# A change to a kernel

A Trainium2 kernel in raw Bass. Each change is traced through the code before it is run; then its result is given, and at the end why.

## The inputs

From the reference program:

~~~python
kernel_name = 'mk_seq_preln_d1_jaxref_r8_11cc29'
~~~

The reference program's inputs, by name, type and shape:

~~~text
L0_attn_x: float32 [4, 256, 512]
L0_attn_in_proj_w: float32 [18560, 512]
L0_attn_conv_w: float32 [10240, 1, 4]
L0_attn_conv_b: float32 [10240]
L0_attn_dt_bias: float32 [128]
L0_attn_A_log: float32 [128]
L0_attn_D: float32 [128]
L0_attn_norm_w: float32 [8192]
L0_attn_out_proj_w: float32 [512, 8192]
L0_ffn_w1: float32 [1792, 512]
L0_ffn_w1_scale: float32 [14, 4]
L0_ffn_w3: float32 [1792, 512]
L0_ffn_w3_scale: float32 [14, 4]
L0_ffn_w2: float32 [512, 1792]
L0_ffn_w2_scale: float32 [4, 14]
~~~

## The kernel

This version passes the check below. Parts that the changes do not touch are left out, as marked.

~~~python
from contextlib import ExitStack
import concourse.bass as bass
from concourse import mybir
F32 = mybir.dt.float32
F32R = mybir.dt.float32r
BF16 = mybir.dt.bfloat16
ALU = mybir.AluOpType
ACT = mybir.ActivationFunctionType
AX = mybir.AxisListType.X
P = 128
B, S, HID = 4, 256, 512
H, HD, N, G, K = 128, 64, 128, 8, 4
INTER = H * HD
TOK = B * S
HALF = TOK // 2
TT = TOK // P
KD = HID // P
TILES = INTER // P
TPG = TILES // G
PAR = K + 3
FF = 1792
FC = 256
NFC = FF // FC
# ... lines 24 to 31 stand in the diff
    def at(self, g, j, n):
        return g * (TPG * self.step + self.win) + j * self.step + (self.start + n)
    def window(self, g, n):
        return g * (TPG * self.step + self.win) + (TPG * self.step + self.start + n)
def over_tiles(eng, step, window):
    with eng.Fori(0, G - 1) as g:
        with eng.Fori(0, TPG // 2) as p:
# ... lines 39 to 41 left out
    with eng.Fori(0, TPG // 2 - 1) as p:
        step(G - 1, 2 * p, 0, True, True)
        step(G - 1, 2 * p + 1, 1, True, True)
    step(G - 1, TPG - 2, 0, True, False)
    step(G - 1, TPG - 1, 1, False, False)
    window(G - 1, False)
def over_chunks(eng, chunk):
    with eng.Fori(0, NFC // 2) as p:
        chunk(2 * p, 0, True)
        chunk(2 * p + 1, 1, True)
# ... lines 52 to 58 stand in the diff
        def sem(name):
            return ctx.enter_context(nc.semaphore(name))
        xhi = sb("xhi", [P, KD, TOK], F32R)
        xlo = sb("xlo", [P, KD, TOK], F32R)
        gated = sb("gated", [P, TPG, TOK])
        resid = sb("resid", [P, TT, HID])
        wo_hi = sb("wo_hi", [P, TPG, HID], F32R)
        wo_lo = sb("wo_lo", [P, TPG, HID], F32R)
        wo_raw = sb("wo_raw", [P, HID])
        w_raw = sb("w_raw", [P, 2, HID])
        w_hi = sb("w_hi", [P, 2, 2, HID], F32R)
        w_lo = sb("w_lo", [P, 2, 2, HID], F32R)
        g_hi = sb("g_hi", [P, 2, 4, P], F32R)
        g_lo = sb("g_lo", [P, 2, 4, P], F32R)
        v = sb("v", [P, 2, HALF])
        hs = sb("hs", [P, 2, TOK])
        gate = sb("gate", [P, 2, TOK])
        xdt = sb("xdt", [P, TT, P])
# ... lines 77 to 84 stand in the diff
        dt = sb("dt", [P, TT, H])
        ident = sb("ident", [P, P])
        upto = sb("upto", [P, P])
        ones = sb("ones", [P, 1])
        par_sb = sb("par_sb", [P, TILES, PAR])
        parbc_sb = sb("parbc_sb", [P, G, 2, K + 1])
        stats = sb("stats", [P, 2, 6])
        mv = sb("mv", [P, TT, 2])
        rstd = sb("rstd", [P, TT])
        minus_half = sb("minus_half", [P, TT])
        rg = sb("rg", [P, TT])
        qs = sb("qs", [P, 2, 4])
        qr = sb("qr", [P, 2, 4])
        flat = gated[:, :, :].rearrange("p a f -> p (a f)")
        xn = flat[:, 0:2 * HID].rearrange("p (a f) -> p a f", a=2)
        pre = [flat[:, i * TOK:(i + 1) * TOK] for i in range(TPG)]
        dtv, dte, dtu, dtl, dtq, dta = pre[1:7]
# ... lines 102 to 111 stand in the diff
        s1_sb, s3_sb, s2_sb = [xdt[:, i, 0:NFC * 8].rearrange("p (c n k) -> p c n k", c=NFC, n=2) for i in range(3)]
        six = [wo_hi[:, 2 * i:2 * i + 2, :].rearrange("p a f -> p (a f)") for i in range(4)] + \
              [wo_lo[:, 2 * i:2 * i + 2, :].rearrange("p a f -> p (a f)") for i in range(4)] + \
              [w_hi[:, i, :, :].rearrange("p a f -> p (a f)") for i in range(2)] + \
              [w_lo[:, i, :, :].rearrange("p a f -> p (a f)") for i in range(2)]
# ... lines 117 to 120 left out
        def bank(name):
            return ctx.enter_context(nc.psum_tensor(name, [P, HALF], F32))
        proj = [bank("proj0"), bank("proj1")]
        diff = [bank("diff0"), bank("diff1")]
        ybank = [bank("y0"), bank("y1")]
# ... lines 126 to 132 stand in the diff
        s_wdt = sem("wdt_loaded")
        s_ffs = sem("ffn_scales_loaded")
        s_const = sem("consts_made")
        s_wdt_split = sem("wdt_split")
# ... lines 137 to 153 left out
        s_dta = sem("dt_times_a")
        s_cum = sem("cumulative_sums")
        s_cumread = sem("cumulative_sums_read")
        s_part = [sem(f"exact_part{k}") for k in range(3)]
# ... lines 158 to 164 stand in the diff
        ready = Tally(sem("proj_ready"), 8, 4, 4)
        taken = Tally(sem("proj_taken"), 8, 4, 4)
        tap = Tally(sem("tap_done"), 6, 2, 4)
        convs = Tally(sem("conv_inner"), 12, 4, 8)
        tanh = Tally(sem("tanh_done"), 8, 4, 4)
        silu = Tally(sem("silu_done"), 6, 2, 4)
        turned = Tally(sem("hs_transposed"), 0, 2)
        xdts = Tally(sem("xdt_done"), 1, 2)
# ... lines 173 to 181 stand in the diff
        woraw = Tally(sem("wo_raw_loaded"), 0, 16)
        woscaled = Tally(sem("wo_scaled"), 0, 1)
        wohi = Tally(sem("wo_upper"), 0, 1)
        wolo = Tally(sem("wo_lower"), 1, 1)
        varr = Tally(sem("var_ready"), 0, 0, 1)
        rdone = Tally(sem("rms_done"), 0, 0, 2)
        rroot = Tally(sem("rms_root"), 0, 0, 1)
        zeroed = Tally(sem("squares_zeroed"), 1, 0, 1)
        ghi = Tally(sem("g_upper"), 1, 0, 16)
        glo = Tally(sem("g_lower"), 2, 0, 16)
        gused = Tally(sem("g_used"), 2, 0, 16)
        oadded = Tally(sem("out_added"), 2, 0, TT)
        cbr = Tally(sem("cb_ready"), 1, 0, 1)
        cbd = Tally(sem("cb_done"), 3, 0, 3)
# ... lines 196 to 210 left out
        def halves(t, h):
            return t[:, h * HALF:(h + 1) * HALF]
# ... lines 213 to 215 left out
        def _(sp):
            for t in range(TT):
                sp.dma_start(resid[:, t, :], x[t * P:(t + 1) * P, :]).then_inc(s_x[t], 16)
                if t == 1:
                    sp.dma_start(wdt_raw, wdt).then_inc(s_wdt, 16)
                    sp.dma_start(bias_bc, dt_bias.partition_broadcast(P)).then_inc(s_par, 16)
                    sp.dma_start(nega_bc, a_log.partition_broadcast(P)).then_inc(s_par, 16)
            sp.dma_start(par_sb[:, :, :], par).then_inc(s_par, 16)
            sp.dma_start(parbc_sb[:, :, :, :], parbc).then_inc(s_par, 16)
            def load_pair(n, before):
                for i in range(2):
                    if before is not None:
                        sp.wait_ge(split.sem, before + (i - 1))
# ... lines 229 to 260 stand in the diff
            over_tiles(sp, step, window)
            sp.wait_ge(yready.sem, yready.window(G - 1, 0))
            sp.wait_ge(mdone.sem, mdone.window(G - 1, 0))
            def load_ffn(c, first):
                for w, src in enumerate((w1, w3, w2)):
                    if not first:
                        sp.wait_ge(f_hid, 3 * c + w - 2)
                        sp.wait_ge(f_lod, 3 * c + w - 2)
                    sp.dma_start(f_raw[w], src[c, :, :]).then_inc(f_ld[w], 16)
            sp.dma_start(s1_sb[:, :, :, :], s1.partition_broadcast(P)).then_inc(s_ffs, 16)
            sp.dma_start(s3_sb[:, :, :, :], s3.partition_broadcast(P)).then_inc(s_ffs, 16)
            sp.dma_start(s2_sb[:, :, :, :], s2.partition_broadcast(P)).then_inc(s_ffs, 16)
            load_ffn(0, True)
            with sp.Fori(1, NFC) as c:
                load_ffn(c, False)
            for t in range(TT):
                sp.wait_ge(f_acc, TT * (NFC - 1) + t + 3)
                sp.dma_start(out[t * P:(t + 1) * P, :], resid[:, t, :]).then_inc(s_out, 16)
            sp.wait_ge(s_out, 16 * TT)
        @block.gpsimd
        def _(pool):
            e = nc.gpsimd
            pool.sem_inc(gdone.sem, 2)
            pool.sem_inc(sacc.sem, 2)
            pool.sem_inc(glo.sem, 2)
            pool.sem_inc(wolo.sem, 1)
            e.memset(ident[:, :], 0.0).then_inc(s_const, 1)
            e.memset(upto[:, :], 1.0).then_inc(s_const, 1)
            e.memset(after, 1.0).then_inc(s_const, 1)
            e.memset(minus_half[:, :], -0.5).then_inc(s_const, 1)
            pool.wait_ge(s_const, 4)
            e.affine_select(out=ident[:, :], in_=ident[:, :], compare_op=ALU.not_equal, fill=1.0,
                            base=0, pattern=[[-1, P]], channel_multiplier=1).then_inc(s_const, 1)
            e.affine_select(out=upto[:, :], in_=upto[:, :], compare_op=ALU.is_ge, fill=0.0,
                            base=0, pattern=[[1, P]], channel_multiplier=-1).then_inc(s_const, 1)
            e.affine_select(out=after, in_=after, compare_op=ALU.is_gt, fill=0.0,
                            base=0, pattern=[[-1, P]], channel_multiplier=1).then_inc(s_const, 1)
            def roots(n, at, first, count):
                pool.wait_ge(n["var"], at)
                cols = slice(first, first + count)
# ... lines 301 to 315 stand in the diff
            e.tensor_tensor(wo_lo[:, 0, :], wdt_raw, wo_hi[:, 0, :].bitcast(F32), ALU.subtract)\
                .then_inc(s_wdt_split, 1)
            def split_piece(slot, i, parts):
                pool.wait_ge(upper.sem, parts + (i + 1))
                e.tensor_tensor(w_lo[:, slot, i, :], w_raw[:, i, :],
                                w_hi[:, slot, i, :].bitcast(F32), ALU.subtract).then_inc(split.sem, 1)
            def split_pair(slot, parts):
                for i in range(2):
# ... lines 324 to 337 stand in the diff
                    split_pair(par_, split.at(g, j, 0))
                pool.wait_ge(wohi.sem, wohi.at(g, j, 1))
                e.tensor_tensor(wo_lo[:, bass.ds(j, 1), :].rearrange("p a f -> p (a f)"), wo_raw[:, :],
                                wo_hi[:, bass.ds(j, 1), :].rearrange("p a f -> p (a f)").bitcast(F32),
                                ALU.subtract).then_inc(wolo.sem, 1)
# ... lines 343 to 349 stand in the diff
                                    gate[:, par_:par_ + 1, h * HALF:(h + 1) * HALF], ALU.mult)\
                        .then_inc(gdone.sem, 1)
                for h in range(2 if nxt else 0):
                    pool.wait_ge(gdone.sem, gdone.at(g, j, h + 1))
                    pool.wait_ge(sacc.sem, sacc.at(g, j, h - 1))
                    pool.sem_inc(s_held_p)
                    one = gated[:, bass.ds(j, 1), h * HALF:(h + 1) * HALF]
                    e.tensor_tensor(sq[:, h:h + 1, :], one, one, ALU.mult).then_inc(sqs.sem, 1)
                pool.wait_ge(zeroed.sem, zeroed.at(g, 0, 0))
                for h in range(2):
                    pool.wait_ge(sqs.sem, sqs.at(g, j, h + 1))
                    pool.wait_ge(sacc.sem, sacc.at(g, j, h - 1))
                    e.tensor_tensor(halves(sqacc, h), halves(sqacc, h), sq[:, h, :], ALU.add)\
                        .then_inc(sacc.sem, 1)
            def window(g, nxt):
                def lower(i):
# ... lines 366 to 370 left out
                    e.tensor_tensor(g_lo[:, kk, :, :], gated[:, 4 * kk:4 * kk + 4, t * P:(t + 1) * P],
                                    g_hi[:, kk, :, :].bitcast(F32), ALU.subtract).then_inc(glo.sem, 1)
# ... lines 373 to 391 left out
            def dequantise(c, w):
                sc = (s1_sb, s3_sb, s2_sb)[w]
                pool.wait_ge(f_ld[w], 16 * c + 16)
                if w < 2:
                    raw = f_raw[w].rearrange("p (k n f) -> p n k f", k=KD, n=2)
                    scale = sc[:, bass.ds(c, 1), :, :].rearrange("p a n k -> p (a n) k")
                else:
                    raw = f_raw[w].rearrange("p (k n f) -> p k n f", k=2, n=4)
                    scale = sc[:, bass.ds(c, 1), :, :].rearrange("p a k n -> p (a k) n")
                shape = list(raw.shape)
                e.tensor_tensor(raw, raw, scale.unsqueeze(3).broadcast_to(shape), ALU.mult).then_inc(f_deq, 1)
            def ffn_lower(c, par_, w):
                pool.wait_ge(f_hid, 3 * c + w + 1)
                e.tensor_tensor(f_lo[par_][w], f_raw[w], f_hi[par_][w].bitcast(F32),
                                ALU.subtract).then_inc(f_lod, 1)
# ... lines 407 to 415 left out
        def _(act):
            e = nc.scalar
            act.sem_inc(ghi.sem, 1)
# ... lines 419 to 422 left out
            def upper_pair(slot, n):
                for i in range(2):
                    act.wait_ge(s_raw[i], 16 * n + 16)
                    e.copy(w_hi[:, slot, i, :], w_raw[:, i, :]).then_inc(upper.sem, 1)
            act.wait_ge(s_wdt, 16)
            e.copy(wo_hi[:, 0, :], wdt_raw).then_inc(s_wdt_split, 1)
# ... lines 429 to 433 left out
            e.activation(nega_bc, nega_bc, ACT.Exp).then_inc(s_expa, 1)
            for h in range(2):
                act.wait_ge(s_dtp, h + 1)
                e.copy(halves(dt_heads, h), ybank[h][:, :]).then_inc(s_dtc, 1)
            def tap3(h, weights, nready, vfree, banks=proj):
# ... lines 439 to 442 left out
                act.sem_inc(s_held_a)
                e.activation(v[:, h, :], banks[h][:, :], ACT.Identity, bias=weights(K), scale=weights(K - 1))\
                    .then_inc(tap.sem, 1)
# ... lines 446 to 452 left out
            def gate_tanh(dst, h, nready):
                act.wait_ge(ready.sem, nready)
                e.activation(halves(dst, h), proj[h][:, :], ACT.Tanh, scale=0.5).then_inc(tanh.sem, 1)
# ... lines 456 to 459 left out
            e.activation(dte, dtv, ACT.Abs).then_inc(s_abs, 1)
            act.wait_ge(s_abs, 1)
            e.activation(dtq, dte, ACT.Tanh, scale=0.5).then_inc(s_th, 1)
            act.wait_ge(s_th, 1)
            e.activation(dte, dte, ACT.Exp, scale=-1.0).then_inc(s_exp, 1)
# ... lines 465 to 475 left out
                    hs_tanh(bc[:, i, :], h, k0 + 2 * i + h + 1)
            w = bc_weights(0, 0)
            tap3(0, w, 5, 1, bc_banks[0][0])
            tap3(1, w, 6, 2, bc_banks[0][0])
# ... lines 480 to 534 stand in the diff
                act.wait_ge(woraw.sem, woraw.at(g, j, 16))
                act.wait_ge(gused.sem, gused.at(g, 0, 0))
                e.activation(wo_raw[:, :], wo_raw[:, :], ACT.Copy,
                             scale=par_sb[:, bass.ds(TPG * g + j, 1), K + 2:K + 3].rearrange("p a b -> p (a b)"))\
# ... lines 539 to 542 left out
                e.copy(wo_hi[:, bass.ds(j, 1), :].rearrange("p a f -> p (a f)"), wo_raw[:, :])\
                    .then_inc(wohi.sem, 1)
                if not nxt:
                    for h in range(2):
                        act.wait_ge(gdone.sem, gdone.at(g, j, h + 1))
                        act.wait_ge(sacc.sem, sacc.at(g, j, h - 1))
                        e.activation(sq[:, h:h + 1, :], gated[:, bass.ds(j, 1), h * HALF:(h + 1) * HALF],
                                     ACT.Square).then_inc(sqs.sem, 1)
            def window(g, nxt):
                def g_upper(i):
# ... lines 553 to 557 left out
                    e.copy(g_hi[:, kk, :, :], gated[:, 4 * kk:4 * kk + 4, t * P:(t + 1) * P]).then_inc(ghi.sem, 1)
                if nxt:
                    act.wait_ge(yready.sem, yready.window(g, 0))
# ... lines 561 to 577 left out
            def weights_upper(c, par_, w):
                act.wait_ge(f_deq, 3 * c + w + 1)
                e.copy(f_hi[par_][w], f_raw[w]).then_inc(f_hid, 1)
# ... lines 581 to 584 left out
            def tanh_half(c, t):
                act.wait_ge(f_gu, TT * c + t + 1)
                act.wait_ge(f_guf, TT * c + t + 1)
                e.activation(fh[:, t % 2, :], proj[t % 2][:, 0:FC], ACT.Tanh, scale=0.5).then_inc(f_th, 1)
# ... lines 589 to 607 left out
        def _(pe):
# ... lines 609 to 614 left out
            pe.sem_inc(yready.sem, 1)
            pe.sem_inc(gused.sem, 2)
            pe.sem_inc(f_tr, 2)
            pe.sem_inc(f_y, 2)
            def turn_x(n, t, src):
# ... lines 620 to 622 left out
                for k in range(KD):
                    mm = e.transpose(xbank[t % 4][:, k * P:(k + 1) * P], src[:, k * P:(k + 1) * P], ident[:, :])
                mm.then_inc(n["turned"], 1)
            pe.wait_ge(s_const, 7)
# ... lines 627 to 629 left out
            for h in range(2):
                pe.wait_ge(n1["lower"], TT // 2 * (h + 1))
                for k in range(KD):
                    mm = three(ybank[h][:, :], wo_hi[:, 0, k * P:(k + 1) * P], wo_lo[:, 0, k * P:(k + 1) * P],
                               xhi[:, k, h * HALF:(h + 1) * HALF], xlo[:, k, h * HALF:(h + 1) * HALF],
                               k == 0, k == KD - 1)
                mm.then_inc(s_dtp, 1)
            def project(slot, piece, h, nsplit, nfree, banks=proj):
# ... lines 638 to 640 left out
                for k in range(KD):
                    mm = three(banks[h][:, :], w_hi[:, slot, piece, k * P:(k + 1) * P],
# ... lines 643 to 645 left out
                mm.then_inc(ready.sem, 1)
# ... lines 647 to 651 left out
            dt_turned = (trb, misc)
            for h in range(2):
                pe.wait_ge(s_dtc, h + 1)
                for c in range(TT // 2):
                    first = h * HALF + c * P
                    mm = e.transpose(dt_turned[h][:, c * P:(c + 1) * P], dt_heads[:, first:first + P], ident[:, :])
                mm.then_inc(s_dtt, 1)
            for n in range(1, CUM_AFTER + 1):
                first_unit(n)
            pe.wait_ge(s_dta, 1)
            for c in range(TT):
# ... lines 663 to 672 stand in the diff
                pe.wait_ge(silu.sem, nsilu)
                for b in range(B):
                    first, second = 2 * b * P, (2 * b + 1) * P
                    cols = slice(b * P, (b + 1) * P)
                    e.matmul(diff[0][:, cols], bc[:, 0, first:first + P], bc[:, 1, first:first + P], start=True, stop=True)
# ... lines 678 to 684 stand in the diff
                def turn(h):
                    pe.wait_ge(silu.sem, silu.at(g, j, h - 1) if par_ else silu.at(g, j, 0))
                    pe.wait_ge(xdts.sem, xdts.at(g, j, h))
                    for c in range(4):
                        mm = e.transpose(trb[:, c * P:(c + 1) * P],
# ... lines 690 to 745 stand in the diff
                        if n == 2:
                            pe.wait_ge(mdone.sem, mdone.window(g, 0))
                        project(1, n // 2, n % 2, split.window(g, n // 2 - 1), taken.window(g, min(n - 1, 0)),
                                bc_banks[1][n // 2])
                pe.wait_ge(s_const, 14)
                pe.wait_ge(sacc.sem, sacc.window(g, 0))
                for t in range(TT):
                    mm = e.matmul(misc[:, t:t + 1], sqacc[:, t * P:(t + 1) * P], ones[:, :], start=True, stop=True)
                mm.then_inc(varr.sem, 1)
                pe.wait_ge(wolo.sem, wolo.window(g, 0))
                pe.wait_ge(ysum.sem, ysum.window(g, 0))
                for i in range(16):
# ... lines 758 to 761 left out
                    for k in range(4):
                        first, last = kk == 0 and k == 0, kk == 1 and k == 3
# ... lines 764 to 767 left out
                        mm = e.matmul(o, g_lo[:, kk, k, :], wo_hi[:, kt, :], start=False, stop=last)
                    mm.then_inc(gused.sem, 1)
# ... lines 770 to 779 left out
            def gate_up(c, par_, t):
                pe.wait_ge(f_lod, 3 * c + 2)
                pe.wait_ge(f_guf, TT * c + t + 1)
                for w in range(2):
                    for k in range(KD):
                        mm = three(proj[t % 2][:, w * FC:(w + 1) * FC],
# ... lines 786 to 788 left out
                mm.then_inc(f_gu, 1)
            gate_up(0, 0, 0)
            def chunk(c, par_, nxt):
                def down(t):
# ... lines 793 to 795 left out
                    for k in range(2):
                        mm = three(ybank[t % 2][:, :], ht_hi[:, t % 2, k, :], ht_lo[:, t % 2, k, :],
                                   f_hi[par_][2][:, k * HID:(k + 1) * HID], f_lo[par_][2][:, k * HID:(k + 1) * HID],
                                   k == 0, k == 1)
                    mm.then_inc(f_y, 1)
                for t in range(TT):
# ... lines 802 to 809 left out
                    for k in range(2):
                        mm = e.transpose(diff[t % 2][:, k * P:(k + 1) * P], fh[:, 2 + t % 2, k * P:(k + 1) * P], ident[:, :])
                    mm.then_inc(f_tr, 1)
# ... lines 813 to 815 left out
        def _(dve):
            e = nc.vector
            links = [0]
            def link(ins):
# ... lines 820 to 828 stand in the diff
            dve.sem_inc(f_acc, 2)
            def moments(t):
                link(e.bn_stats(stats[:, t % 2, :], resid[:, t, :]))
                e.bn_aggr(mv[:, t, :], stats[:, t % 2, :]).then_inc(s_mv, 1)
            def variances(n, nmv, first, count):
                dve.wait_ge(s_mv, nmv)
                cols = slice(first, first + count)
                e.tensor_scalar(rstd[:, cols], mv[:, cols, 1:2].rearrange("p t a -> p (t a)"), EPS, None, ALU.add)\
                    .then_inc(n["var"], 1)
            def normalise(dst, t):
                return e.tensor_scalar(dst, resid[:, t, :], mv[:, t, 0:1], rstd[:, t:t + 1],
                                       ALU.subtract, ALU.mult)
            def x_lower(n, t):
                dve.wait_ge(n["upper"], t + 1)
                cols = slice(t * P, (t + 1) * P)
                e.tensor_tensor(xlo[:, :, cols], xbank[t % 4][:, :].rearrange("p (k f) -> p k f", k=KD),
                                xhi[:, :, cols].bitcast(F32), ALU.subtract).then_inc(n["lower"], 1)
# ... lines 846 to 861 left out
            e.tensor_scalar(par_sb[:, :, 0:K + 1], par_sb[:, :, 0:K + 1], 0.5, None, ALU.mult).then_inc(s_halved, 1)
            e.tensor_scalar(parbc_sb[:, :, :, :], parbc_sb[:, :, :, :], 0.5, None, ALU.mult).then_inc(s_halved, 1)
            def conv_rest(h, weights, ntap, nconv, between=(), banks=proj):
                dve.wait_ge(tap.sem, ntap)
                dst, src = per_batch(v[:, h, :]), per_batch(banks[h][:, :])
                for d in range(1, K):
                    if d > 1:
                        dve.wait_ge(convs.sem, nconv + (d - 1))
                    e.scalar_tensor_tensor(dst[:, :, d:S], src[:, :, 0:S - d], weights(K - 1 - d),
                                           dst[:, :, d:S], ALU.mult, ALU.add)\
                        .then_inc(taken.sem if d == K - 1 else convs.sem, 1)
                    if d <= len(between):
                        between[d - 1]()
# ... lines 875 to 895 left out
            for h in range(2):
                dve.wait_ge(s_dtt, h + 1)
                e.tensor_tensor(halves(dtv, h).rearrange("p (t f) -> p t f", t=4),
                                dt_turned[h][:, :].rearrange("p (t f) -> p t f", t=4),
                                bias_bc.unsqueeze(1).broadcast_to([P, 4, H]), ALU.add).then_inc(s_dtv, 1)
            conv_rest(1, w, 2, 2)
            dve.wait_ge(s_exp, 1)
            e.tensor_scalar(dtu, dte, 1.0, None, ALU.add).then_inc(s_u, 1)
# ... lines 904 to 907 left out
            link(e.scalar_tensor_tensor(dte, dtu, -1.0, dte, ALU.add, ALU.subtract))
            link(e.scalar_tensor_tensor(dtq, dtq, 1.0, dte, ALU.add, ALU.mult))
            dve.wait_ge(s_ln, 1)
            link(e.scalar_tensor_tensor(dtq, dtq, -0.5, dtl, ALU.mult, ALU.add))
            link(e.scalar_tensor_tensor(dtq, dtv, 0.0, dtq, ALU.max, ALU.add))
            dt_flat = dt[:, :, :].rearrange("p t f -> p (t f)")
            link(e.tensor_scalar(dt_flat, dtq, 100.0, 0.0, ALU.min, ALU.max))
            dve.wait_ge(s_expa, 1)
            e.scalar_tensor_tensor(dta.rearrange("p (t f) -> p t f", t=TT), dt[:, :, :], -1.0,
                                   nega_bc.unsqueeze(1).broadcast_to([P, TT, H]), ALU.mult, ALU.mult)\
                .then_inc(s_dta, 1)
# ... lines 919 to 924 stand in the diff
                for kind, src in enumerate((diff[0], diff[1], misc)):
                    if kind == 1:
                        ins = e.tensor_copy(cb[:, kind, :], src[:, :])
                    else:
                        ins = e.tensor_tensor(cb[:, kind, :].rearrange("p (b f) -> p b f", b=B),
# ... lines 930 to 935 stand in the diff
                def times_dt(h):
# ... lines 937 to 942 stand in the diff
                    e.tensor_tensor(dst, src, scale, ALU.mult).then_inc(xdts.sem, 1)
                def weigh(q):
# ... lines 945 to 978 stand in the diff
                        bc_tile(g + 1, i, tap.window(g, 0), convs.window(g, 0), tanh.window(g, 0),
                                bc_banks[1][i])
                dve.wait_ge(varr.sem, varr.window(g, 1))
                e.tensor_scalar(rg[:, :], misc[:, 0:TT], 1.0 / (4 * TPG * P), EPS, ALU.mult, ALU.add)\
# ... lines 983 to 985 left out
                e.tensor_scalar(rg[:, :], rg[:, :], 0.5, None, ALU.mult).then_inc(rdone.sem, 1)
                dve.wait_ge(rdone.sem, rdone.window(g, 2))
                for t in range(TT):
                    dve.wait_ge(gused.sem, gused.window(g, 2 * t + 2))
                    dve.wait_ge(oadded.sem, oadded.window(g, t - 1))
                    e.scalar_tensor_tensor(resid[:, t, :], ybank[t % 2][:, :], rg[:, t:t + 1], resid[:, t, :],
                                           ALU.mult, ALU.add).then_inc(oadded.sem, 1)
# ... lines 993 to 1015 left out
            def quantise(t, buf, blocks, link):
# ... lines 1017 to 1021 left out
                scale = q.unsqueeze(2).broadcast_to([P, blocks, QB])
# ... lines 1023 to 1044 left out
            def chunk(c, par_, nxt):
                def h_lower(t):
                    dve.wait_ge(f_hth, TT * c + t + 1)
                    e.tensor_tensor(ht_lo[:, t % 2, :, :], diff[t % 2][:, 0:FC].rearrange("p (a f) -> p a f", a=2),
                                    ht_hi[:, t % 2, :, :].bitcast(F32), ALU.subtract).then_inc(f_htl, 1)
                def add_y(t):
                    dve.wait_ge(f_y, TT * c + t + 3)
                    dve.wait_ge(f_acc, TT * c + t + 2)
                    e.tensor_tensor(resid[:, t, :], resid[:, t, :], ybank[t % 2][:, :], ALU.add).then_inc(f_acc, 1)
# ... lines 1054 to 1104 left out
~~~

## The check

Each version is built for the chip and then run in the instruction-level simulator with its race detector on. The run must end, and the outputs must be finite and agree with the reference within bounds. A version can fail by a data race, a semaphore race, a deadlock, NaN or inf, wrong values, a read of memory that it has not written, or a refusal by the build. The simulator fills memory that was never written with NaN and refuses most reads of bytes that still belong to an earlier tile. The race detector takes semaphore waits and drains, with what follows from them, as order. Queue order serves between TensorE's matmuls and transposes, except in the row-tile case below; on another engine it does not order a compute instruction's write after an earlier compute instruction's read, whatever the distance. It also counts as data races, when nothing orders them, two engines on one PSUM bank and 32-partition quadrant, reads included; two matmuls from different row tiles of one tiling mode into one bank and quadrant; and two Pool instructions in which different Q7 cores both read or both write the same 16 partitions, the cores being counted from each operand's start partition. A wait on an engine's compute instruction covers its earlier compute instructions. Most reads of SBUF or PSUM bytes last written under another tensor's name are refused, padding included.

## Change 1, to the kernel above

~~~diff
--- before.py
+++ after.py
@@ -24,8 +24,7 @@
 QB = 128
 FP8_MAX = 448.0
 EPS = 1e-5
-UNITS = 6
-SLOT = [0, 1, 2, 3, 0, 1]
+UNITS = 4
 class Tally:
     def __init__(self, sem, start, step, window=0):
         self.sem, self.start, self.step, self.win = sem, start, step, window
@@ -52,7 +51,7 @@
     chunk(NFC - 1, 0, False)
 def mamba_ffn(nc, x, win, wdt, par, parbc, dt_bias, a_log, wout, w1, w3, w2, s1, s3, s2, out):
     rows_r = nc.dram_tensor("rows_r", (3, H, TOK), BF16, kind="Internal").ap()
-    rows_l = nc.dram_tensor("rows_l", (3, B, H, 3, P), BF16, kind="Internal").ap()
+    grown = nc.dram_tensor("grown", (H, HALF), F32, kind="Internal").ap()
     with ExitStack() as ctx:
         def sb(name, shape, dt=F32):
             return ctx.enter_context(nc.sbuf_tensor(name, shape, dt))
@@ -77,8 +76,11 @@
         M = sb("M", [P, 4, HALF])
         bc = M[:, :, :].rearrange("p (a u) f -> p a (u f)", a=2)
         cb = sb("cb", [P, 3, HALF])
-        row_r = sb("row_r", [P, 2, 2, TOK], BF16)
-        row_l = sb("row_l", [P, 2, 2, 3 * P], BF16)
+        row_r = sb("row_r", [P, 2, TOK], BF16)
+        row_l = sb("row_l", [P, 2, 2 * P], BF16)
+        dt_rest = sb("dt_rest", [P, B, H])
+        xrest = sb("xrest", [P, B, P])
+        decayed = sb("decayed", [P, HALF])
         sq = sb("sq", [P, 2, HALF])
         after, bias_bc, nega_bc = [sq[:, 0, i * P:(i + 1) * P] for i in range(3)]
         sqacc = sb("sqacc", [P, TOK])
@@ -102,10 +104,8 @@
         wdt_raw = pre[7][:, 0:HID]
         dt_heads = xdt[:, :, :].rearrange("p t f -> p (t f)")
         acum, rem = dtv, dtu
-        rev, revrem = dte[:, 0:HALF], dte[:, HALF:TOK]
+        grow = dte[:, 0:HALF]
         r_part = flat[:, 4 * TOK:6 * TOK].bitcast(BF16)[:, 0:3 * TOK].rearrange("p (k f) -> p k f", k=3)
-        neg_part = flat[:, 6 * TOK:8 * TOK].bitcast(BF16)[:, 0:3 * TOK].rearrange("p (k f) -> p k f", k=3)
-        rev_part = pre[0].bitcast(BF16)[:, 0:3 * HALF].rearrange("p (k f) -> p k f", k=3)
         f_raw = [M[:, 0:2, :].rearrange("p a f -> p (a f)"), M[:, 2:4, :].rearrange("p a f -> p (a f)"),
                  cb[:, 0:2, :].rearrange("p a f -> p (a f)")]
         fh = flat[:, 3 * TOK:4 * TOK].rearrange("p (a f) -> p a f", a=4)
@@ -126,7 +126,6 @@
         trb = bank("trb")
         misc = bank("misc")
         xbank = proj + diff
-        dbank = diff + [misc]
         bc_banks = ((diff, proj), (proj, diff))
         s_x = [sem(f"x{t}_loaded") for t in range(TT)]
         s_par = sem("params_loaded")
@@ -158,7 +157,9 @@
         s_rest = sem("rest_of_parts")
         s_rows = sem("rows_stored")
         s_raw = [sem("w_raw0_loaded"), sem("w_raw1_loaded")]
-        s_rowq = [sem("rows_even_loaded"), sem("rows_odd_loaded")]
+        s_rowq = sem("rows_loaded")
+        s_grown = sem("decayed_loaded")
+        s_rest_dt = sem("dt_rest_made")
         s_out = sem("out_stored")
         split = Tally(sem("w_split"), 6, 2, 2)
         upper = Tally(sem("w_upper"), 6, 2, 2)
@@ -173,9 +174,10 @@
         dready = Tally(sem("diff_ready"), 0, UNITS)
         dbound = Tally(sem("diff_bounded"), 0, 4)
         edone = Tally(sem("exp_done"), 0, UNITS)
-        mdone = Tally(sem("decay_done"), 3, UNITS)
+        mdone = Tally(sem("decay_done"), 2, UNITS)
+        scaled = Tally(sem("past_scaled"), 0, 1)
         yready = Tally(sem("y_ready"), 1, 3)
-        ysum = Tally(sem("y_summed"), 2, 2)
+        ysum = Tally(sem("y_summed"), 3, 3)
         gdone = Tally(sem("gated_done"), 2, 2)
         sqs = Tally(sem("squares_done"), 0, 2)
         sacc = Tally(sem("squares_added"), 2, 2)
@@ -229,32 +231,36 @@
                     sp.dma_start(w_raw[:, i, :], win[n, i, :, :]).then_inc(s_raw[i], 16)
             for n in range(3):
                 load_pair(n, 2 * n if n else None)
-            def load_rows(t, par_):
-                sp.dma_start(row_r[0:3, par_, :, :], rows_r[:, bass.ds(2 * t, 2), :]).then_inc(s_rowq[par_], 16)
+            def load_rows(t):
+                sp.dma_start(row_r[0:3, :, :], rows_r[:, bass.ds(2 * t, 2), :]).then_inc(s_rowq, 16)
                 for k in range(3):
-                    sp.dma_start(row_l[3 + 4 * k:7 + 4 * k, par_, :, :].rearrange("b h f -> b (h f)"),
-                                 rows_l[k, :, bass.ds(2 * t, 2), :, :].rearrange("b h q f -> b (h q f)"))\
-                        .then_inc(s_rowq[par_], 16)
+                    sp.dma_start(row_l[3 + 4 * k:7 + 4 * k, :, :],
+                                 rows_r[k, bass.ds(2 * t, 2), :].rearrange("h (b f) -> b h f", b=B)).then_inc(s_rowq, 16)
+            def load_decayed(t):
+                for head in range(2):
+                    sp.dma_start(decayed[head * HD:(head + 1) * HD, :],
+                                 grown[bass.ds(2 * t + head, 1), :].rearrange("a f -> (a f)").partition_broadcast(HD))\
+                        .then_inc(s_grown, 16)
+            sp.wait_ge(s_cumread, 3)
+            sp.dma_start(grown, grow).then_inc(s_rows, 16)
             for k in range(3):
-                sp.wait_ge(s_part[k], 3)
+                sp.wait_ge(s_part[k], 1)
                 sp.dma_start(rows_r[k, :, :], r_part[:, k, :]).then_inc(s_rows, 16)
-                sp.dma_start(rows_l[k, :, :, 1, :].rearrange("b h l -> h b l"),
-                             rev_part[:, k, :].rearrange("h (b l) -> h b l", b=B)).then_inc(s_rows, 16)
-                for z in range(2):
-                    sp.dma_start(rows_l[k, :, :, 2 * z, :].rearrange("b h l -> h b l"),
-                                 neg_part[:, k, :].rearrange("h (b z l) -> h z b l", z=2, b=B)[:, z, :, :])\
-                        .then_inc(s_rows, 16)
-            sp.wait_ge(s_rows, 16 * 12)
+            sp.wait_ge(s_rows, 16 * 4)
             sp.wait_ge(s_const, 13)
-            load_rows(0, 0)
+            load_rows(0)
+            load_decayed(0)
             def step(g, j, par_, nxt, nxt2):
                 sp.wait_ge(wolo.sem, wolo.at(g, j, 0))
                 sp.dma_start(wo_raw[:, :], wout[TPG * g + j, :, :]).then_inc(woraw.sem, 16)
                 if nxt:
-                    sp.wait_ge(dready.sem, dready.at(g, j, 1))
-                    load_rows(TPG * g + j + 1, 1 - par_)
+                    sp.wait_ge(dready.sem, dready.at(g, j, UNITS))
+                    load_rows(TPG * g + j + 1)
                 if nxt2:
                     load_pair(9 * g + j + 3, split.at(g, j, 0))
+                if nxt:
+                    sp.wait_ge(scaled.sem, scaled.at(g, j, 1))
+                    load_decayed(TPG * g + j + 1)
             def window(g, nxt):
                 if nxt:
                     load_pair(9 * g + 11, split.window(g, 0))
@@ -301,15 +307,15 @@
                 e.tensor_tensor(rstd[:, cols], rstd[:, cols], minus_half[:, cols], ALU.pow).then_inc(n["rstd"], 1)
             roots(n1, 1, 0, TT // 2)
             roots(n1, 2, TT // 2, TT // 2)
-            e.memset(row_r[:, :, :, :], 0.0).then_inc(s_const, 1)
-            e.memset(row_l[:, :, :, :], 0.0).then_inc(s_const, 1)
+            e.memset(row_r[:, :, :], 0.0).then_inc(s_const, 1)
+            e.memset(row_l[:, :, :], 0.0).then_inc(s_const, 1)
             pool.wait_ge(s_const, 9)
-            e.memset(row_l[0:3, :, :, :], 1.0).then_inc(s_const, 1)
-            columns = row_r[:, :, :, :].rearrange("p a h (b f) -> p (a h) b f", b=B)
+            e.memset(row_l[0:3, :, :], 1.0).then_inc(s_const, 1)
+            columns = row_r[:, :, :].rearrange("p h (b f) -> p h b f", b=B)
             for k in range(3):
                 pool.wait_ge(s_const, 10 + k)
-                e.affine_select(out=columns, in_=columns, compare_op=ALU.not_equal, fill=1.0, base=-3 - 4 * k,
-                                pattern=[[0, 4], [-1, B], [0, S]], channel_multiplier=1).then_inc(s_const, 1)
+                e.affine_select(out=columns, in_=columns, compare_op=ALU.not_equal, fill=-1.0, base=-3 - 4 * k,
+                                pattern=[[0, 2], [-1, B], [0, S]], channel_multiplier=1).then_inc(s_const, 1)
             e.memset(ones[:, :], 1.0).then_inc(s_const, 1)
             e.memset(sqacc[:, :], 0.0).then_inc(zeroed.sem, 1)
             pool.wait_ge(s_wdt_split, 1)
@@ -324,14 +330,11 @@
                     split_piece(slot, i, parts)
             split_pair(0, 0)
             split_pair(1, 2)
-            wholes = ((acum, rem, r_part), (rev, revrem, rev_part))
-            for i, (whole, rest, parts) in enumerate(wholes):
-                pool.wait_ge(s_part[0], i + 1)
-                e.tensor_tensor(rest, whole, parts[:, 0, :], ALU.subtract).then_inc(s_rest, 1)
-            for i, (whole, rest, parts) in enumerate(wholes):
-                pool.wait_ge(s_rest, i + 1)
-                pool.wait_ge(s_part[1], i + 1)
-                e.tensor_tensor(parts[:, 2, :], rest, parts[:, 1, :], ALU.subtract).then_inc(s_part[2], 1)
+            pool.wait_ge(s_part[0], 1)
+            e.tensor_tensor(rem, acum, r_part[:, 0, :], ALU.subtract).then_inc(s_rest, 1)
+            pool.wait_ge(s_rest, 1)
+            pool.wait_ge(s_part[1], 1)
+            e.tensor_tensor(r_part[:, 2, :], rem, r_part[:, 1, :], ALU.subtract).then_inc(s_part[2], 1)
             split_pair(1, 4)
             def step(g, j, par_, nxt, nxt2):
                 if nxt2:
@@ -343,7 +346,7 @@
                 pool.wait_ge(ghi.sem, ghi.at(g, 0, 0))
                 pool.wait_ge(glo.sem, glo.at(g, 0, 0))
                 for h in range(2):
-                    pool.wait_ge(ysum.sem, ysum.at(g, j, h + 1))
+                    pool.wait_ge(ysum.sem, ysum.at(g, j, 3))
                     pool.wait_ge(taken.sem, taken.at(g, j, 0))
                     e.tensor_tensor(gated[:, bass.ds(j, 1), h * HALF:(h + 1) * HALF],
                                     hs[:, par_:par_ + 1, h * HALF:(h + 1) * HALF],
@@ -480,55 +483,43 @@
             act.wait_ge(s_cum, 2)
             for h in range(2):
                 e.copy(halves(acum, h), ybank[h][:, :]).then_inc(s_cumread, 1)
-            e.copy(rev, misc[:, :]).then_inc(s_cumread, 1)
-            act.wait_ge(s_cumread, 3)
+            act.wait_ge(s_cumread, 2)
             e.copy(r_part[:, 0, :], acum).then_inc(s_part[0], 1)
-            e.copy(rev_part[:, 0, :], rev).then_inc(s_part[0], 1)
+            e.activation(grow.rearrange("h (b l) -> h b l", b=B),
+                         acum.rearrange("h (b z l) -> h z b l", b=B, z=2)[:, 1, :, :], ACT.Exp).then_inc(s_cumread, 1)
+            e.activation(dt_rest[:, :, :].rearrange("p b h -> p (b h)"), misc[:, :], ACT.Exp).then_inc(s_rest_dt, 1)
             hs_tanh(bc[:, 0, :], 0, 5)
             hs_tanh(bc[:, 0, :], 1, 6)
-            act.wait_ge(s_part[0], 2)
-            e.activation(neg_part[:, 0, :], r_part[:, 0, :], ACT.Copy, scale=-1.0).then_inc(s_part[0], 1)
             act.wait_ge(s_rest, 1)
             e.copy(r_part[:, 1, :], rem).then_inc(s_part[1], 1)
-            act.wait_ge(s_rest, 2)
-            e.copy(rev_part[:, 1, :], revrem).then_inc(s_part[1], 1)
             w = bc_weights(0, 1)
             tap3(0, w, 7, 3, bc_banks[0][1])
             tap3(1, w, 8, 4, bc_banks[0][1])
-            act.wait_ge(s_part[1], 2)
-            e.activation(neg_part[:, 1, :], r_part[:, 1, :], ACT.Copy, scale=-1.0).then_inc(s_part[1], 1)
             hs_tanh(bc[:, 1, :], 0, 7)
-            act.wait_ge(s_part[2], 2)
-            e.activation(neg_part[:, 2, :], r_part[:, 2, :], ACT.Copy, scale=-1.0).then_inc(s_part[2], 1)
             hs_tanh(bc[:, 1, :], 1, 8)
             upper_pair(1, 2)
             def step(g, j, par_, nxt, nxt2):
-                def decay(q):
-                    act.wait_ge(dready.sem, dready.at(g, j, q + 1))
-                    e.activation(dbank[q % 3][:, :], dbank[q % 3][:, :], ACT.Exp).then_inc(edone.sem, 1)
                 def decays(q):
                     for n in (q, q + 1):
                         act.wait_ge(dready.sem, dready.at(g, j, n + 1))
-                        e.activation(dbank[n % 3][:, :], dbank[n % 3][:, :], ACT.Relu, scale=-1.0)\
+                        e.activation(diff[n % 2][:, :], diff[n % 2][:, :], ACT.Relu, scale=-1.0)\
                             .then_inc(dbound.sem, 1)
                     for n in (q, q + 1):
-                        act.wait_ge(dbound.sem, dbound.at(g, j, n + 1 if q == 0 else n - 1))
-                        e.activation(dbank[n % 3][:, :], dbank[n % 3][:, :], ACT.Exp, scale=-1.0)\
+                        act.wait_ge(dbound.sem, dbound.at(g, j, n + 1))
+                        e.activation(diff[n % 2][:, :], diff[n % 2][:, :], ACT.Exp, scale=-1.0)\
                             .then_inc(edone.sem, 1)
                 decays(0)
                 w = tile_weights(TPG * g + j + 1)
                 if nxt:
                     tap3(0, w, ready.at(g, j, 1), silu.at(g, j, -1))
-                decay(2)
-                decay(3)
                 if nxt:
                     tap3(1, w, ready.at(g, j, 2), silu.at(g, j, 0))
                     act.wait_ge(gdone.sem, gdone.at(g, j, 0))
                     hs_tanh(hs[:, 1 - par_, :], 0, taken.at(g, j, 1))
+                decays(2)
                 if nxt2:
                     act.wait_ge(ready.sem, ready.at(g, j, 0))
                     upper_pair(par_, 9 * g + j + 3)
-                decays(4)
                 if nxt:
                     hs_tanh(hs[:, 1 - par_, :], 1, taken.at(g, j, 2))
                     gate_tanh(gate[:, 1 - par_, :], 0, ready.at(g, j, 3))
@@ -663,10 +654,8 @@
                 mm = e.matmul(ybank[c // 4][:, (c % 4) * P:(c % 4 + 1) * P], dta[:, c * P:(c + 1) * P],
                               upto[:, :], start=True, stop=True)
             mm.then_inc(s_cum, 1)
-            for b in range(B):
-                mm = e.matmul(misc[:, b * P:(b + 1) * P], dta[:, 2 * b * P:(2 * b + 1) * P],
-                              after, start=True, stop=True)
-            mm.then_inc(s_cum, 1)
+            e.matmul(misc[:, :].rearrange("p (b h) -> p b h", b=B), after,
+                     dta.rearrange("p (b z h) -> p z b h", b=B, z=2)[:, 0, :, :], start=True, stop=True).then_inc(s_cum, 1)
             for n in range(CUM_AFTER + 1, 8):
                 first_unit(n)
             def cbs(nsilu):
@@ -678,7 +667,8 @@
                     e.matmul(diff[1][:, cols], bc[:, 0, first:first + P], bc[:, 1, second:second + P], start=True, stop=True)
                     mm = e.matmul(misc[:, cols], bc[:, 0, second:second + P], bc[:, 1, second:second + P], start=True, stop=True)
                 mm.then_inc(cbr.sem, 1)
-            pe.wait_ge(s_cumread, 3)
+            pe.wait_ge(s_cumread, 2)
+            pe.wait_ge(s_rest_dt, 1)
             cbs(6)
             def step(g, j, par_, nxt, nxt2):
                 t = hs[:, par_, :]
@@ -690,56 +680,50 @@
                                          t[:, h * HALF + c * P:h * HALF + (c + 1) * P], ident[:, :])
                     mm.then_inc(turned.sem, 1)
                 def exponents(q):
-                    kind, head = q // 2, q % 2
-                    pe.wait_ge(mdone.sem, mdone.at(g, j, q - 2))
-                    at_l = row_r[:, par_, head, :].rearrange("p (b z l) -> p z b l", b=B, z=2)[:, int(kind > 0), :, :]
-                    e.matmul(dbank[q % 3][:, :].rearrange("p (b l) -> p b l", b=B),
-                             row_l[:, par_, head, kind * P:(kind + 1) * P], at_l,
-                             start=True, stop=True).then_inc(dready.sem, 1)
+                    z, head = q // 2, q % 2
+                    pe.wait_ge(mdone.sem, mdone.at(g, j, q - 1))
+                    at_l = row_r[:, head, :].rearrange("p (b z l) -> p z b l", b=B, z=2)[:, z, :, :]
+                    e.matmul(diff[q % 2][:, :].rearrange("p (b l) -> p b l", b=B),
+                             row_l[:, head, z * P:(z + 1) * P], at_l, start=True, stop=True).then_inc(dready.sem, 1)
                 def unit(n):
                     project(1 - par_, n // 2, n % 2, split.at(g, j, n // 2 - 1), taken.at(g, j, n - 1))
-                def y_first():
-                    pe.wait_ge(mdone.sem, mdone.at(g, j, 2))
+                def y_past():
                     pe.wait_ge(xdts.sem, xdts.at(g, j, 2))
                     pe.wait_ge(ysum.sem, ysum.at(g, j, 0))
+                    for b in range(B):
+                        mm = e.matmul(misc[:, b * P:(b + 1) * P], xrest[:, b, :], cb[:, 1, b * P:(b + 1) * P],
+                                      start=True, stop=True)
+                    mm.then_inc(yready.sem, 1)
+                def y_own():
+                    pe.wait_ge(mdone.sem, mdone.at(g, j, UNITS))
                     pe.wait_ge(oadded.sem, oadded.at(g, 0, 0))
                     for b in range(B):
-                        for head in range(2):
-                            mm = e.matmul(ybank[b // 2][head * HD:(head + 1) * HD, (b % 2) * S:(b % 2) * S + P],
-                                          xdt[:, 2 * b, head * HD:(head + 1) * HD],
-                                          M[:, SLOT[head], b * P:(b + 1) * P], start=True, stop=True)
-                    mm.then_inc(yready.sem, 1)
-                def y_second():
-                    pe.wait_ge(mdone.sem, mdone.at(g, j, 6))
-                    for b in range(B):
-                        for part in range(2):
+                        for z in range(2):
                             for head in range(2):
-                                mm = e.matmul(
-                                    ybank[b // 2][head * HD:(head + 1) * HD, (b % 2) * S + P:(b % 2 + 1) * S],
-                                    xdt[:, 2 * b + part, head * HD:(head + 1) * HD],
-                                    M[:, SLOT[2 + 2 * part + head], b * P:(b + 1) * P],
-                                    start=(part == 0), stop=(part == 1))
+                                first = (b % 2) * S + z * P
+                                mm = e.matmul(ybank[b // 2][head * HD:(head + 1) * HD, first:first + P],
+                                              xdt[:, 2 * b + z, head * HD:(head + 1) * HD],
+                                              M[:, 2 * z + head, b * P:(b + 1) * P], start=True, stop=True)
                         if b % 2:
                             mm.then_inc(yready.sem, 1)
                 turn(0)
-                pe.wait_ge(s_rowq[par_], (TPG * 32) * g + 32 * j + (64 - 32 * par_))
+                pe.wait_ge(s_rowq, (TPG * 64) * g + 64 * j + 64)
                 pe.wait_ge(cbd.sem, cbd.at(g, 0, 0))
                 exponents(0)
                 exponents(1)
                 if nxt:
                     unit(0)
                 turn(1)
+                if nxt:
+                    unit(1)
                 exponents(2)
                 exponents(3)
                 if nxt:
-                    unit(1)
-                y_first()
-                exponents(4)
-                exponents(5)
-                if nxt:
                     unit(2)
+                y_past()
+                if nxt:
                     unit(3)
-                y_second()
+                y_own()
             def window(g, nxt):
                 if nxt:
                     for n in range(4):
@@ -820,9 +804,9 @@
                 ins.then_inc(s_dve, 1)
                 links[0] += 1
                 dve.wait_ge(s_dve, links[0])
-            dve.sem_inc(mdone.sem, 3)
+            dve.sem_inc(mdone.sem, 2)
             dve.sem_inc(xdts.sem, 1)
-            dve.sem_inc(ysum.sem, 2)
+            dve.sem_inc(ysum.sem, 3)
             dve.sem_inc(oadded.sem, 2)
             dve.sem_inc(f_guf, 2)
             dve.sem_inc(f_htl, 2)
@@ -919,6 +903,9 @@
             gate_silu(gate[:, 0, :], 1, 4)
             bc_tile(0, 0, 2, 4, 4, bc_banks[0][0])
             bc_tile(0, 1, 2, 4, 4, bc_banks[0][1])
+            dve.wait_ge(s_rest_dt, 1)
+            e.tensor_tensor(dt_rest[:, :, :], dt_rest[:, :, :],
+                            dt[:, :, :].rearrange("p (b z) h -> p z b h", z=2)[:, 0, :, :], ALU.mult).then_inc(s_rest_dt, 1)
             def cbs_kept(ncb):
                 dve.wait_ge(cbr.sem, ncb)
                 mask = upto[:, :].unsqueeze(1).broadcast_to([P, B, P])
@@ -930,6 +917,7 @@
                                               src[:, :].rearrange("p (b f) -> p b f", b=B), mask, ALU.mult)
                     ins.then_inc(cbd.sem, 1)
             cbs_kept(1)
+            dve.wait_ge(s_rest_dt, 2)
             def step(g, j, par_, nxt, nxt2):
                 t = TPG * g + j
                 y = hs[:, par_, :]
@@ -937,6 +925,10 @@
                     dve.wait_ge(turned.sem, turned.at(g, j, h + 1))
                     if h == 0:
                         dve.wait_ge(yready.sem, yready.at(g, j, 0))
+                    early = trb[:, :].rearrange("p (b z a f) -> p z b a f", b=2, z=2, a=2)[:, 0, :, :, :]
+                    rest = dt_rest[:, 2 * h:2 * h + 2, bass.ds(2 * t, 2)].unsqueeze(3).broadcast_to([P, 2, 2, HD])
+                    e.tensor_tensor(xrest[:, 2 * h:2 * h + 2, :].rearrange("p b (a f) -> p b a f", a=2), early, rest,
+                                    ALU.mult)
                     src = trb[:, :].rearrange("p (c a f) -> p c a f", c=4, a=2)
                     dst = xdt[:, 4 * h:4 * h + 4, :].rearrange("p c (a f) -> p c a f", a=2)
                     scale = dt[:, 4 * h:4 * h + 4, bass.ds(2 * t, 2)].unsqueeze(3).broadcast_to([P, 4, 2, HD])
@@ -945,34 +937,38 @@
                     dve.wait_ge(edone.sem, edone.at(g, j, q + 1))
                     if q == 0:
                         dve.wait_ge(cbd.sem, cbd.at(g, 0, 0))
-                    if q == 4:
-                        dve.wait_ge(yready.sem, yready.at(g, j, 1))
-                    e.tensor_tensor(M[:, SLOT[q], :], dbank[q % 3][:, :], cb[:, q // 2, :], ALU.mult)\
+                    e.tensor_tensor(M[:, q, :], diff[q % 2][:, :], cb[:, 2 * (q // 2), :], ALU.mult)\
                         .then_inc(mdone.sem, 1)
+                def scale_past():
+                    dve.wait_ge(yready.sem, yready.at(g, j, 1))
+                    dve.wait_ge(s_grown, (TPG * 32) * g + 32 * j + 32)
+                    e.tensor_tensor(misc[:, :], misc[:, :], decayed[:, :], ALU.mult).then_inc(scaled.sem, 1)
                 w = tile_weights(t + 1)
                 times_dt(0)
                 weigh(0)
                 weigh(1)
                 times_dt(1)
                 if nxt:
-                    conv_rest(0, w, tap.at(g, j, 1), convs.at(g, j, 0),
-                              (lambda: weigh(2), lambda: weigh(3)))
+                    conv_rest(0, w, tap.at(g, j, 1), convs.at(g, j, 0))
                     conv_rest(1, w, tap.at(g, j, 2), convs.at(g, j, 2),
                               (lambda: hs_silu(hs[:, 1 - par_, :], 0, tanh.at(g, j, 1)),))
-                else:
-                    weigh(2)
-                    weigh(3)
-                weigh(4)
-                weigh(5)
+                weigh(2)
+                weigh(3)
                 if nxt:
                     hs_silu(hs[:, 1 - par_, :], 1, tanh.at(g, j, 2))
                     gate_silu(gate[:, 1 - par_, :], 0, tanh.at(g, j, 3))
+                scale_past()
+                if nxt:
                     gate_silu(gate[:, 1 - par_, :], 1, tanh.at(g, j, 4))
                 own = tile_weights(t)
                 for h in range(2):
                     dve.wait_ge(yready.sem, yready.at(g, j, h + 2))
                     e.scalar_tensor_tensor(halves(y, h), halves(y, h), own(K + 1), ybank[h][:, :],
                                            ALU.mult, ALU.add).then_inc(ysum.sem, 1)
+                dve.wait_ge(scaled.sem, scaled.at(g, j, 1))
+                dve.wait_ge(ysum.sem, ysum.at(g, j, 2))
+                late = y.rearrange("p (b z l) -> p z b l", b=B, z=2)[:, 1, :, :]
+                e.tensor_tensor(late, late, misc[:, :].rearrange("p (b l) -> p b l", b=B), ALU.add).then_inc(ysum.sem, 1)
             def window(g, nxt):
                 if nxt:
                     for i in range(2):
~~~

### Trace

1. Hunks in order.
- `UNITS` 6 to 4, `SLOT` gone.
- DRAM `rows_l` replaced by `grown` (H, HALF).
- `row_r`, `row_l` single-buffered; new `dt_rest`, `xrest`, `decayed`.
- `rev`, `neg_part` views gone; `grow` is `dte[:, 0:HALF]`.
- `dbank` gone; decays now use `diff` only, and `misc` carries the past part.
- Semaphores: one `s_rowq`, `s_grown`, `s_rest_dt`; `mdone` start 2, `scaled`, `ysum` 3/3.
- SP: `load_rows`, `load_decayed`, new store list.
- Pool: memset shapes, fill -1.0, shorter split, gating at `ysum` 3.
- ACT: `grow` and `dt_rest` Exp, `decays(0)`, `decays(2)`.
- PE: one `after` matmul, `exponents`, `y_past`, `y_own`.
- DVE: `dt_rest` product, `xrest`, `scale_past`, `late` add.

2. Space. Per partition `row_r` goes 8192 to 4096 bytes and `row_l` 3072 to 1024, a saving of 6144. `dt_rest`, `xrest` and `decayed` are 2048 each, 6144 in all. Net zero; PSUM banks are unchanged.

3. Mathematics of the decay. `upto[p,i]` is 1 for i>=p, so `acum` is the inclusive sum per 128-token chunk. `after[p,i]` is 1 for p>i; the new matmul has `after` as lhsT, giving out[m,(b h)] = the sum over k>m of `dta` in chunk 2b. Its moving operand `dta.rearrange("p (b z h) -> p z b h")[:,0]` is [128,4,128], N = 512, one bank. Own chunk: `row_l[0:3]`=1 against the three parts of r(l), plus r(s) of batch b in rows 3+4k+b against the -1 that `affine_select` puts at p = 3+4k+b. The sum is r(l)-r(s). `Relu` with scale -1 and then `Exp` with scale -1 gives exp(min(x,0)), masked by `cb` kinds 0 and 2 through `2 * (q // 2)`. Past: x·dt·exp(rest of the first chunk), times C·B in `cb[:,1]`, times exp(`acum` of the second chunk). This is the cross-chunk product split in two; every exponent is non-positive. Values agree.

4. Do the layouts agree? `cb[:,1]` is [s in first, l in second] from `bc[:,0,first]`, `bc[:,1,second]`; `xrest[:, 2h+b, :]` has batch 2h+b from `early`, the z=0 member of `trb`'s four chunks. The output is [head·64+d, b·128+l]. `decayed` rows head·64.. take `grown` row 2t+head, columns (b l), and `grow` was written as [h,b,l]. `late` is z=1 of "p (b z l)", 4·2·128 = 1024. All indices match.

5. Start-up order. `grow` aliases `dte`, and `r_part` aliases `dtl` and `dtq`: are DVE's reads of those over? DVE ends them at `s_dta`; PE waits 1, then `s_cum`; ACT waits `s_cum` 2. Closed. Two copies and the `grow` Exp bring `s_cumread` to 3, which SP awaits before storing `grown`. ACT's own wait for 2 orders `acum` before the Exp. Four stores give `s_rows` 64, awaited before `load_rows(0)` and `load_decayed(0)`, so the DRAM reads follow. The later overwrite of these `gated` regions by Pool follows through `s_rowq`, PE, `ysum`.

6. `s_const`: 7 + 2 memsets = 9, ones in rows 0-2 = 10, three selects = 13. SP waits 13 before writing either row buffer. The unused rows are zero, so the 128-row contraction reads no unwritten bytes.

7. `s_rest_dt`: ACT Exp raises it to 1; PE waits 1 before `cbs(6)` rewrites `misc`. DVE waits 1, multiplies, raises it to 2, then waits 2 before the steps read it. DVE increments only after its own wait for 1, so the PE wait is met by ACT's increment alone.

8. DMA counts. `load_rows` is 1+3 DMAs, 64 per tile; PE waits 512g+64j+64 = 64t+64. The next load waits `dready.at(g,j,4)`, the last matmul on these buffers. First tile 64, t=9 640, t=63 4096. The Trainium skill warns that two DMAs in flight on one semaphore can satisfy an intermediate count early; here each wait is for the full total, and nothing later is issued until after it. `s_grown`: 32 per tile, waited at 32t+32, reload only after `scaled.at(g,j,1)` = 8g+j+1. Closed likewise.

9. `diff` as two buffers. Unit q needs unit q-2 weighed: true count 4t+q-1. `mdone.at(g,j,q-1)` is 4t+2+q-1 with 2 added at start. For q=0 at t=1: 5, true 3, units 0..2 of t=0 done, and unit 2 used `diff[0]`. Exact. `dbound` gets 4 per step; `decays(2)` waits at 3 and 4, matching n+1. In `weigh`, DVE reads `diff` only after `edone`.

10. `misc`. `y_past` writes it after `ysum.at(g,j,0)` = 3t+3, with 3 added at start, so the previous `late` add has finished. At t=0 the earlier DVE reads in `cbs_kept` precede `xdts`, which `y_past` awaits at 3. DVE then waits `yready.at(g,j,1)`, scales in place, waits `scaled` and `ysum.at(g,j,2)`, adds. In the window PE writes `misc` after `sacc.window`, which follows `gdone`, which now follows `ysum` 3. No two engines meet on the bank. Four `start=True` matmuls there use disjoint columns and none accumulates, so cleared bits do no harm.

11. `xrest` has no increment of its own. The next DVE instruction increments `xdts`, and a wait on it covers the earlier one. Rewriting it for t+1 comes after `yready.at(g,j,0)`, hence after the last `y_past` and `y_own`; the same wait frees `xdt` and `M`.

12. `y_own` needs `mdone.at(g,j,4)`, true 4t+4. `ybank` is free through `y_past`'s `ysum` wait, earlier on PE, and `oadded`. Heads lie on partitions 0-63 and 64-127 with K=128, so these are column tiles, which the Trainium skill allows in one bank; each z has its own columns.

13. Deadlock, step j with `nxt`. PE: exponents 0,1; unit 0; turn 1; unit 1; exponents 2,3; unit 2; `y_past`; unit 3; `y_own`. ACT: decays 0,1; taps; `hs_tanh`; decays 2,3; `upper_pair`. DVE: weigh 0,1; both `conv_rest`; weigh 2,3; silus; `scale_past`. `conv_rest(1)` needs unit 1, which stands before exponents 2, and `hs_tanh(0)`, which stands before `decays(2)`. Unit 2 needs `taken` 1, unit 3 `taken` 2, both earlier on DVE than `scale_past`. Does `upper_pair` close a loop? It needs SP's `load_pair`, after `dready` 4; exponents 3 needs only weigh 1. SP then blocks on `scaled`, which needs tile j's own `decayed`, loaded one step earlier, and weights of tile j+1, also earlier. No cycle.

14. Legality and ends. `late`, `scale_past` and `xrest` each have one PSUM and one SBUF input, fp32; Pool touches no PSUM. SP's final waits on `yready.window` and `mdone.window` cover reads of `cb`, `M` and `xdt` before FFN loads. Some window and FFN lines are left out; `dbank` or `SLOT` there cannot be ruled out from print.

15. Weighing. No printed line yields a fault. The riskiest new access is the reuse of `misc` between PE and DVE, closed by `pe.wait_ge(ysum.sem, ysum.at(g, j, 0))` and the third `ysum` increment. The forecast is a pass.

Verdict before the run: it passes the check (chance of passing: 85 in 100).

### Result

The version passed the check. It also gave the right result on a Trainium2 chip.

## Why change 1 passed

A near version failed with a data race:

~~~text
RaceCondition: Single-core race (core 0)
READ(dt_rest) without proper synchronization with prior op WRITE(dt_rest) which is DVE instruction #72, but this READ is only synchronized with DVE instructions through #71.
Prior Instruction I-5249 : DVE TensorTensor wait:S[dt_rest_made]>=1 out=[dt.float32@dt_rest_set:[[512, 128], [1, 512]]] in=[dt.float32@dt_rest_set:[[512, 128], [1, 512]], dt.float32@dt_set:[[1024, 128], [256, 4], [1, 128]]] op=AluOpType.mult  update:S[dt_rest_made]++1
[cut]
~~~

From that version to this one:

~~~diff
--- before.py
+++ after.py
@@ -918,4 +918,5 @@
                     ins.then_inc(cbd.sem, 1)
             cbs_kept(1)
+            dve.wait_ge(s_rest_dt, 2)
             def step(g, j, par_, nxt, nxt2):
                 t = TPG * g + j
~~~

The most easily broken place is `dt_rest`. ACT writes it with `Exp`, DVE multiplies it in place, and `times_dt` then reads it on DVE as `rest` to form `xrest`. The multiply raises `s_rest_dt` from 1 to 2, and `dve.wait_ge(s_rest_dt, 2)`, placed before `step`, makes the engine wait for that write.

The near version lacks only this line. Its message names a READ of `dt_rest` not ordered after the DVE multiply, #72, and synchronized with DVE only through #71. The reader is cut; it is likely the `xrest` product.

The deciding rule comes from the message: queue order on DVE does not order a read after an earlier write. The Trainium skill agrees that the DVE drain does not make a same-engine read-after-write safe. It also says one intervening DVE op removes the stale read, and `cbs_kept` puts three there, so stale data on the chip in the near version is doubtful (not run).

The other risk, `misc`, is kept right by the `scaled` wait before the `late` add and by `pe.wait_ge(ysum.sem, ysum.at(g, j, 0))`, which counts that add.

The trace in hindsight. The forecast was right. Step 7 decided it: the multiply raises `s_rest_dt` to 2 and DVE "then waits 2 before the steps read it", which is the line whose absence failed in the near version. Recounted: 6144 bytes freed and 6144 added, `s_rowq` 640 at tile 9 and 4096 at tile 63, `mdone` 5 with true count 3, `xdts` 3.

Step 15 ranked `misc` as the riskiest access; the near run shows the `dt_rest` wait was also essential. Step 14 left a doubt about `dbank` or `SLOT` in left-out lines, and the passing build and run settle it.

To carry over. When a change adds an in-place VectorE write that later VectorE instructions read, check that before the first read a semaphore wait reaches that write's own increment or that of a later VectorE compute instruction, or that an explicit drain stands between, even with other VectorE work in between.
